# Stacked attention and feed-forward layers over 32 batches of tokens

A Trainium2 kernel in raw Bass, and a series of changes to it. Each change is traced through the code, then its result is given.

The kernel keeps the activations of 32 batches in SBUF and runs attention and feed-forward layers over them, one block of engine programs per layer. Within a layer every compute engine walks the same steps `t`, and each step works on batches at several offsets from `t`, so the tensor, scalar, vector and gpsimd engines form a software pipeline. In attention, the tensor engine's projections, transposes and weighted sums pass through a ring of four PSUM banks. Each named fill is counted by `filled` and `emptied` semaphores, kept separately for the scalar and the vector engine that drain it. Scores have PSUM banks of their own, double-buffered SBUF tensors are chosen by `at.n % 2`, and counting semaphores such as `exp_ready`, `inverted`, `divided` and `shifted` order the softmax between engines.

## The inputs

The reference program's inputs, by name, type and shape:

~~~text
x: float32 [32, 128, 128]
ctx_768: float32 [32, 128, 96]
L0_xattn_ln1_g: float32 [128]
L0_xattn_ln1_b: float32 [128]
L0_xattn_Wq1: float32 [128, 1024]
L0_xattn_Wk1: float32 [128, 1024]
L0_xattn_Wv1: float32 [128, 1024]
L0_xattn_Wo1: float32 [1024, 128]
L0_xattn_bo1: float32 [128]
L0_xattn_ln2_g: float32 [128]
L0_xattn_ln2_b: float32 [128]
L0_xattn_Wq2: float32 [128, 1024]
L0_xattn_Wk2: float32 [96, 1024]
L0_xattn_Wv2: float32 [96, 1024]
L0_xattn_Wo2: float32 [1024, 128]
L0_xattn_bo2: float32 [128]
L0_xattn_ln3_g: float32 [128]
L0_xattn_ln3_b: float32 [128]
L0_xattn_Wp: float32 [128, 1024]
L0_xattn_bp: float32 [1024]
L0_xattn_Wf2: float32 [512, 128]
L0_xattn_bf2: float32 [128]
L1_xattn_Wq: float32 [128, 128]
L1_xattn_bq: float32 [128]
L1_xattn_Wk: float32 [96, 128]
L1_xattn_bk: float32 [128]
L1_xattn_Wv: float32 [96, 128]
L1_xattn_bv: float32 [128]
L1_xattn_Wo: float32 [128, 128]
L1_xattn_bo: float32 [128]
L1_xattn_ln_g: float32 [128]
L1_xattn_ln_b: float32 [128]
L1_xattn_W1: float32 [128, 512]
L1_xattn_b1: float32 [512]
L1_xattn_W2: float32 [512, 128]
L1_xattn_b2: float32 [128]
L2_xattn_Wq: float32 [128, 1024]
L2_xattn_Wk: float32 [96, 1024]
L2_xattn_Wv: float32 [96, 1024]
L2_xattn_Wo: float32 [1024, 128]
L2_xattn_bo: float32 [128]
L2_xattn_gamma: float32 [128]
L2_xattn_beta: float32 [128]
L3_xattn_Wq: float32 [128, 128]
L3_xattn_Wk: float32 [128, 96]
L3_xattn_Wv: float32 [128, 96]
L3_xattn_Wo: float32 [128, 128]
L3_xattn_bo: float32 [128]
~~~

## The kernel

This version passes the check below. Parts that the changes do not touch are left out, as marked.

~~~python
from contextlib import ExitStack
import concourse.bass as bass
from concourse import mybir
FP32 = mybir.dt.float32
ALU = mybir.AluOpType
ACT = mybir.ActivationFunctionType
AX = mybir.AxisListType
BATCHES, TOKENS, DIM = 32, 128, 128
CTX = 96
HEADS = 16
WIDE = 64
NARROW = DIM // HEADS
INNER = HEADS * WIDE
EPS = 1e-5
FF_HIDDEN = 4 * DIM
BANK = 512
START_COUNT = 10
SLOT_HEADS = 8
class At:
    def __init__(self, n, i=None):
        self.n, self.i = n, i
    def plus(self, k):
        return At(self.n + k, self.i)
# ... lines 24 to 28 left out
    def index(self):
        return self.times(1)
class Ring:
    BANKS = 4
    def __init__(self, order, steps, batches, other_orders):
        self.batches = batches
        self.nth, self.fill, self.at_fill = {}, {}, []
# ... lines 36 to 50 left out
    def bank(self, name, at):
        return self.fill[name, at.n] % self.BANKS
    def before(self, name, at):
# ... lines 54 to 57 left out
        return engine, (base if at.i is None else at.i * self.per_step[engine] + base)
def pipeline(engine, step, first, last, steady_first, steady_last, before_loop=lambda: None):
    count = (steady_last - steady_first + 1) // 2 * 2
    for t in range(first, steady_first):
# ... lines 62 to 67 left out
    for t in range(steady_first + count, last + 1):
        step(At(t))
def keep_clock(nc, to, ident, count):
    for _ in range(count):
        nc.tensor.matmul(to, ident[:, :], ident[:, :], start=True, stop=True)
def build(nc, a, out):
    ctx = ExitStack()
    with ctx:
        def sb(name, shape):
            return ctx.enter_context(nc.sbuf_tensor(name, shape, FP32))
        def sem(name):
            return ctx.enter_context(nc.semaphore(name))
# ... lines 80 to 83 left out
        W = {}
# ... lines 85 to 99 left out
        bp = sb("bp", [128, 8])
        b1 = sb("b1", [128, 4])
        norm = {n: (sb(f"{n}_g", [DIM, 1]), sb(f"{n}_b", [DIM, 1])) for n in ("ln1", "ln2", "ln3", "L1_ln", "L2_ln")}
        bias = {n: sb(f"bias_{n}", [128, DIM]) for n in ("L0a", "L0b", "L0ff", "L1", "L1ff", "L2", "L3")}
        minus_half = sb("minus_half", [128, 1])
        eps = sb("eps", [128, 1])
        consts_ready = sem("consts_ready")
        mask_ready = sem("mask_ready")
        ctx_bank_full = sem("ctx_bank_full")
        ctx_bank_copied = {"dve": sem("ctx_bank_copied_dve"), "act": sem("ctx_bank_copied_act")}
        w3_bank_full = sem("w3_bank_full")
        early = BATCHES // 4
        groups = ("x_early", "x", "ctx", "ln1", "L0a_qk", "L0a", "L0b", "L0ff", "L1", "L2", "L3")
        loaded = {g: sem(f"loaded_{g}") for g in groups}
        stored = sem("stored")
        loads = dict.fromkeys(loaded, 0)
        def load(queue, group, dst, src):
            loads[group] += 16
            queue.dma_start(dst, src).then_inc(loaded[group], 16)
# ... lines 119 to 131 left out
        with nc.Block() as block:
            @block.sync
            def _(sp):
                load(sp, "x_early", x[:, 0:early, :], x_dram[:, 0:early, :])
                load_norm(sp, "ln1", "ln1", "L0_xattn_ln1_g", "L0_xattn_ln1_b")
                for w in ("q", "k"):
                    load(sp, "L0a_qk", W["L0a", w][:, :], a[f"L0_xattn_W{w}1"])
            @block.gpsimd
            def _(pool):
                nc.gpsimd.memset(ident[:, :], 0.0).then_inc(consts_ready, 1)
                pool.wait_ge(consts_ready, 1)
                nc.gpsimd.affine_select(out=ident[:, :], in_=ident[:, :], compare_op=ALU.not_equal, fill=1.0,
                                        base=0, pattern=[[-1, 128]], channel_multiplier=1).then_inc(consts_ready, 1)
                nc.gpsimd.memset(minus_half[:, :], -0.5).then_inc(consts_ready, 1)
                nc.gpsimd.memset(eps[:, :], EPS).then_inc(consts_ready, 1)
                pool.wait_ge(consts_ready, 4)
# ... lines 148 to 180 left out
        with nc.sbuf_tensor("ctx_rows", [TOKENS, BATCHES, CTX], FP32) as ctx_rows:
# ... lines 182 to 188 left out
            with ExitStack() as work:
                banks = work.enter_context(nc.psum_tensor("setup_banks", [128, 8, BANK], FP32))
                block = work.enter_context(nc.Block())
                @block.gpsimd
                def _(pool):
                    nc.gpsimd.memset(ctxT[ones_row:ones_row + 1, :, :], 1.0).then_inc(mask_ready, 1)
                    pool.wait_ge(mask_ready, 1)
                    nc.gpsimd.memset(head_mask[:, :], 1.0).then_inc(mask_ready, 1)
                    steps = 2
                    for lo in (0, 64):
                        for base, sign in ((0, 1), (NARROW - 1, -1)):
                            pool.wait_ge(mask_ready, steps)
                            part = head_mask[lo:lo + 64, :]
                            nc.gpsimd.affine_select(out=part, in_=part, compare_op=ALU.is_ge, fill=0.0, base=base,
                                                    pattern=[[-NARROW * sign, SLOT_HEADS]],
                                                    channel_multiplier=sign).then_inc(mask_ready, 1)
                            steps += 1
                    pool.wait_ge(mask_ready, steps)
                @block.tensor
                def _(pe):
                    pe.wait_ge(loaded["ctx"], 16)
                    for n in range(BATCHES // 4):
                        if n >= 4:
                            pe.wait_ge(ctx_bank_copied["act" if n % 2 else "dve"], (n - 4) // 2 + 1)
                        for k in range(4):
                            last = nc.tensor.transpose(banks[0:CTX, 4 + n % 4, 128 * k:128 * k + 128],
                                                       ctx_rows[:, 4 * n + k, :], ident[:, :])
                        last.then_inc(ctx_bank_full, 1)
                    pe.wait_ge(loaded["L3"], 16 * 5)
                    for n, (w, cols) in enumerate((("q", DIM), ("k", CTX), ("v", CTX), ("o", DIM))):
                        nc.tensor.transpose(banks[0:cols, n, 0:DIM], W["L3", w][:, 0:cols],
                                            ident[:, :]).then_inc(w3_bank_full, 1)
                def copy_ctx(n):
                    return (ctxT[0:CTX, 4 * n:4 * n + 4, :],
                            banks[0:CTX, 4 + n % 4, :].rearrange("p (b t) -> p b t", b=4))
                @block.vector
                def _(dve):
                    for n in range(0, BATCHES // 4, 2):
                        dve.wait_ge(ctx_bank_full, n + 1)
                        nc.vector.tensor_copy(*copy_ctx(n)).then_inc(ctx_bank_copied["dve"], 1)
                    for n, (w, rows) in enumerate((("q", DIM), ("k", CTX), ("v", CTX), ("o", DIM))):
                        dve.wait_ge(w3_bank_full, n + 1)
                        nc.vector.tensor_copy(W["L3", w + "T"][0:rows, :], banks[0:rows, n, 0:DIM])
                @block.scalar
                def _(act):
                    for n in range(1, BATCHES // 4, 2):
                        act.wait_ge(ctx_bank_full, n + 1)
                        nc.scalar.activation(*copy_ctx(n), ACT.Copy).then_inc(ctx_bank_copied["act"], 1)
        attention(nc, "L0b", x, x, ctxT, W["L0b", "q"], W["L0b", "k"], W["L0b", "v"], W["L0b", "o"],
                  ident, minus_half, eps, bias["L0b"], norm["ln2"], head=WIDE, kv_rows=CTX, scale=WIDE ** -0.5,
                  waits=[(loaded["L0b"], loads["L0b"])])
        feed_forward(nc, "L0ff", x, x, wp, wf2, bp, bias["L0ff"], norm["ln3"], ident, minus_half, eps, gated=True,
                     waits=[(loaded["L0ff"], loads["L0ff"])])
        with nc.sbuf_tensor("y", [TOKENS, BATCHES, DIM], FP32) as y:
            attention(nc, "L1", x, y, ctxT, W["L1", "q"], W["L1", "k"], W["L1", "v"], W["L1", "o"],
                      ident, minus_half, eps, bias["L1"], None, head=NARROW, kv_rows=CTX + 1, scale=NARROW ** -0.5,
                      waits=[(loaded["L1"], loads["L1"])], q_bias=bq, head_mask=head_mask)
            feed_forward(nc, "L1ff", x, y, w1, w2, b1, bias["L1ff"], norm["L1_ln"], ident, minus_half, eps, gated=False,
                         waits=[(loaded["L1"], loads["L1"])])
        attention(nc, "L2", x, x, ctxT, W["L2", "q"], W["L2", "k"], W["L2", "v"], W["L2", "o"],
                  ident, minus_half, eps, bias["L2"], norm["L2_ln"], head=WIDE, kv_rows=CTX, scale=1.0,
                  out_scale=WIDE ** -0.5, waits=[(loaded["L2"], loads["L2"])])
        attention(nc, "L3", x, x, ctxT, W["L3", "qT"], W["L3", "kT"], W["L3", "vT"], W["L3", "oT"],
                  ident, minus_half, eps, bias["L3"], None, head=NARROW, kv_rows=CTX, scale=NARROW ** -0.5,
                  waits=[(loaded["L3"], loads["L3"])], head_mask=head_mask, store=(out_dram, stored))
def attention(nc, layer, x, dst, ctxT, wq, wk, wv, wo, ident, minus_half, eps, bias_o, norm, *, head, kv_rows,
# ... lines 255 to 277 left out
    GROUP = 4
    QUAD = DIM // 4
    SKEW = QUAD + NARROW
    def here(at, lag):
        return 0 <= at.n + lag < BATCHES
    with ExitStack() as ctx:
        def sb(name, shape):
            return ctx.enter_context(nc.sbuf_tensor(f"{layer}_{name}", shape, FP32))
        def sem(name):
            return ctx.enter_context(nc.semaphore(f"{layer}_{name}"))
# ... lines 288 to 316 left out
        scores = ctx.enter_context(nc.psum_tensor(f"{layer}_scores", [TOKENS, 2, 2, GROUP, TOKENS], FP32))
        ring_banks = ctx.enter_context(nc.psum_tensor(f"{layer}_ring", [128, Ring.BANKS, BANK], FP32))
# ... lines 319 to 344 left out
        def bank(name, at):
            return ring_banks[:, ring.bank(name, at), :]
        def await_filled(engine, name, at):
            engine.wait_ge(filled[ring.engine[name]], ring.count(name, at))
        def await_emptied(engine, name, at):
            engine.wait_ge(emptied[ring.engine[name]], ring.count(name, at))
        def steps(engine, step):
            def before_loop():
                if late_x:
                    engine.wait_ge(*late_x)
            pipeline(engine, step, first, last, steady_first, steady_last, before_loop)
# ... lines 356 to 358 left out
        def _(pe):
            idle_bank = scores[:, 0, 0, 0, :]
            keep_clock(nc, idle_bank, ident, START_COUNT)
            for semaphore, value in tensor_waits or waits:
                pe.wait_ge(semaphore, value)
            def start_fill(name, at):
# ... lines 365 to 368 left out
            def filled_by(instruction, name):
                instruction.then_inc(filled[ring.engine[name]], 1)
            def score(at, s):
                p = at.n % 2
                if wide:
                    await_emptied(pe, f"q{s}", at)
                    await_emptied(pe, f"k{s}", at)
                else:
                    pe.wait_ge(keys_apart, at.times(1, 1))
                if at.n >= 1 and s == 1:
                    pe.wait_ge(shifted, at.times(1, 0))
                for i in range(GROUP if wide else 1):
                    for r in range(2):
                        if at.n >= 1 and s == 0 and i == 0:
                            pe.wait_ge(exp_ready[0], at.times(2, r - 1))
                        part = slice(half_rows * r, half_rows * (r + 1))
                        if wide:
                            c = GROUP * s + i
                            to, q, k = scores[:, s, r, i, :], qT[part, p, c, :], kT[part, p, c, :]
                        else:
                            to, q = scores[:, s, r, :, :], qT[part, p, :]
                            k = k_apart[part, p, GROUP * s:GROUP * (s + 1), :]
                        last = nc.tensor.matmul(to, q, k, start=True, stop=True, tile_position=(half_rows * r, 0))
                last.then_inc(scores_full[s], 1)
            def transpose_probs(at, n):
                s, r = divmod(n, 2)
                if r == 0:
                    if wide:
                        pe.wait_ge(divided, at.times(2, s + 1))
                    else:
                        pe.wait_ge(exp_ready[s], at.times(2, 2) if s == 0 else at.times(1, 1))
                to = start_fill(f"T{n}", at)
                for i in range(GROUP):
                    last = nc.tensor.transpose(to[:, TOKENS * i:TOKENS * (i + 1)], slot_probs(at, s)[:, GROUP * r + i, :],
                                               ident[:, :])
                filled_by(last, f"T{n}")
# ... lines 405 to 414 left out
            def kv_source(at):
                return (hT if self_attention else cT)[0:kv_rows, at.n % 2, :]
            def queries_keys(at, n):
                if n == 0:
                    await_emptied(pe, "hT", at)
                    await_kv_source(at)
                if wide:
                    project_T(f"q{n}", at, wq, hT[:, at.n % 2, :], DIM, n)
                    project_T(f"k{n}", at, wk, kv_source(at), kv_rows, n)
                else:
                    to = start_fill("qk", at)
                    nc.tensor.matmul(to[:, 0:TOKENS], wq[:, :], hT[:, at.n % 2, :], start=True, stop=True)
                    filled_by(nc.tensor.matmul(to[:, TOKENS:2 * TOKENS], wk[0:kv_rows, :], kv_source(at),
                                               start=True, stop=True), "qk")
            def values(at, n):
                if late_weights and at.n == 0 and n == 0:
                    pe.wait_ge(*late_weights)
                to = start_fill(f"v{n}", at)
                cols = BANK if wide else DIM
                filled_by(nc.tensor.matmul(to[:, 0:cols], kv_source(at), wv[0:kv_rows, cols * n:cols * (n + 1)],
                                           start=True, stop=True), f"v{n}")
            def weigh_wide(at, s):
                if s == 0:
                    await_emptied(pe, last_v, at)
                await_emptied(pe, f"T{2 * s + 1}", at)
                to = start_fill(f"PV{s}", at)
                for i in range(GROUP):
                    for r in range(2):
                        h = 2 * (GROUP * s + i) + r
                        last = nc.tensor.matmul(to[WIDE * r:WIDE * (r + 1), TOKENS * i:TOKENS * (i + 1)],
                                                v[:, at.n % 2, WIDE * h:WIDE * (h + 1)],
                                                probsT[:, SLOT_HEADS * s + GROUP * r + i, :],
                                                start=True, stop=True, tile_position=(0, WIDE * r))
                filled_by(last, f"PV{s}")
# ... lines 449 to 460 left out
            def transpose_inverses(at):
                pe.wait_ge(inv_wide_ready, at.times(1, 1))
                filled_by(nc.tensor.transpose(start_fill("iT", at)[:, 0:TOKENS],
                                              inv_wide[:, at.n % 2, :, :].rearrange("p h d -> p (h d)"),
                                              ident[:, :]), "iT")
            def transpose_h(at):
                pe.wait_ge(rows_h_ready, at.times(1, 1))
                filled_by(nc.tensor.transpose(start_fill("hT", at)[:, 0:TOKENS], rows_h[:, :], ident[:, :]), "hT")
            def project_out(at):
                await_emptied(pe, "PV0", at)
                to = start_fill("Wo", at)
                pieces = chunks if wide else 1
                for c in range(pieces):
                    if c == GROUP:
                        await_emptied(pe, "PV1", at)
                    w = wo[:, c, :] if wide else wo[:, :]
                    last = nc.tensor.matmul(to[:, 0:DIM], oT[:, c, :], w, start=c == 0, stop=c == pieces - 1)
                filled_by(last, "Wo")
            def wide_step(t):
                before_last = here(t, 1) and not here(t, 2)
                if here(t, 1):
                    score(t.plus(1), 0)
                if before_last:
                    score(t.plus(1), 1)
                if here(t, -1) and here(t, 1):
                    project_out(t.plus(-1))
                if here(t, 0):
                    transpose_probs(t, 0)
                    transpose_probs(t, 1)
                if here(t, -1) and not here(t, 1):
                    project_out(t.plus(-1))
                if here(t, 2):
                    queries_keys(t.plus(2), 0)
                if here(t, 0):
                    weigh_wide(t, 0)
                if here(t, 1) and not before_last:
                    score(t.plus(1), 1)
                if here(t, 0):
                    transpose_probs(t, 2)
                    transpose_probs(t, 3)
                if here(t, 2):
                    queries_keys(t.plus(2), 1)
                if here(t, 1):
                    values(t.plus(1), 0)
                    values(t.plus(1), 1)
                if here(t, 3):
                    transpose_h(t.plus(3))
                if here(t, 0):
                    weigh_wide(t, 1)
            def narrow_step(t):
                if here(t, 1) and here(t, -1):
                    score(t.plus(1), 0)
                if here(t, -1):
                    weigh_narrow(t.plus(-1))
                if t.n in (-1, 0):
                    queries_keys(t.plus(2), 0)
                    if t.n == -1:
                        keep_clock(nc, idle_bank, ident, START_COUNT)
                    score(t.plus(1), 0)
                if here(t, 3):
                    transpose_h(t.plus(3))
                if here(t, 2) and t.n not in (-1, 0):
                    queries_keys(t.plus(2), 0)
                if here(t, 0):
                    transpose_probs(t, 0)
                    transpose_probs(t, 1)
                if here(t, -1):
                    project_out(t.plus(-1))
                if here(t, 1):
                    score(t.plus(1), 1)
                if here(t, 0):
                    transpose_probs(t, 2)
                    transpose_probs(t, 3)
                if here(t, 1):
                    values(t.plus(1), 0)
                if here(t, 0):
                    transpose_inverses(t)
            steps(pe, wide_step if wide else narrow_step)
        @block.scalar
        def _(act):
            nc.scalar.activation(table_loader[:, :], eps[:, :], ACT.Exp)
            def copied(to, src):
                nc.scalar.activation(to, src, ACT.Copy).then_inc(emptied["act"], 1)
            def exponentiate_0(at, r):
                if r == 0:
                    act.wait_ge(neg_max_ready, at.times(1, 1))
                    if at.n >= 1:
                        act.wait_ge(inverted[0], at.times(1, 0))
                for i in range(GROUP):
                    n = GROUP * r + i
                    done = nc.scalar.activation(slot_probs(at, 0)[:, n, :], scores[:, 0, r, i, :], ACT.Exp, scale=scale,
                                                bias=neg_max[:, n:n + 1], accum_out=sums[:, r, 0, i:i + 1])
                done.then_inc(exp_ready[0], 1)
            def exponentiate_1(at):
                act.wait_ge(shifted, at.times(1, 1))
                nc.scalar.activation(slot_probs(at, 1), slot_probs(at, 1), ACT.Exp, scale=scale).then_inc(exp_ready[1], 1)
            def projections(at, n):
                p = at.n % 2
                if wide:
                    for name, to in ((f"q{n}", qT), (f"k{n}", kT)):
                        await_filled(act, name, at)
                        copied(to[:, p, 4 * n:4 * n + 4, :].rearrange("p c t -> p (c t)"), bank(name, at))
                else:
                    await_filled(act, "qk", at)
                    if at.n >= 2:
                        act.wait_ge(keys_apart, at.times(1, -1))
                    src = bank("qk", at)
                    if q_bias is None:
                        nc.scalar.activation(qT[:, p, :], src[:, 0:TOKENS], ACT.Copy)
                    else:
                        nc.scalar.activation(qT[:, p, :], src[:, 0:TOKENS], ACT.Identity, bias=q_bias[:, :])
                    copied(kT[:, p, :], src[:, TOKENS:2 * TOKENS])
            def values(at):
                if wide:
                    for n in range(2):
                        await_filled(act, f"v{n}", at)
                        copied(v[:, at.n % 2, BANK * n:BANK * (n + 1)], bank(f"v{n}", at))
                else:
                    if at.n == 0:
                        act.wait_ge(v_cleared, 1)
                    await_filled(act, "v0", at)
                    copied(v[:, at.n % 2, :, :].rearrange("p g (j k) -> p g j k", k=SKEW)[:, :, :, 0:NARROW],
                           bank("v0", at)[:, 0:DIM].rearrange("p (g j d) -> p g j d", j=4, d=NARROW))
            def turned_probs(at, n):
                await_filled(act, f"T{n}", at)
                copied(probsT[:, GROUP * n:GROUP * (n + 1), :].rearrange("p h t -> p (h t)"), bank(f"T{n}", at))
            def wide_step(t):
                before_last = here(t, 1) and not here(t, 2)
                if here(t, 0):
                    turned_probs(t, 0)
                    turned_probs(t, 1)
                if here(t, 2):
                    projections(t.plus(2), 0)
                if here(t, 1):
                    exponentiate_0(t.plus(1), 0)
                if before_last:
                    exponentiate_0(t.plus(1), 1)
                if here(t, 0):
                    turned_probs(t, 2)
                    turned_probs(t, 3)
                if here(t, 1) and not before_last:
                    exponentiate_0(t.plus(1), 1)
                if here(t, 2):
                    projections(t.plus(2), 1)
                if before_last:
                    exponentiate_1(t.plus(1))
                if here(t, 1):
                    values(t.plus(1))
                if here(t, 1) and not before_last:
                    exponentiate_1(t.plus(1))
            def narrow_step(t):
                if here(t, 2):
                    projections(t.plus(2), 0)
                if here(t, 1):
                    exponentiate_0(t.plus(1), 0)
                if here(t, 0):
                    turned_probs(t, 0)
                    turned_probs(t, 1)
                if here(t, 1):
                    exponentiate_0(t.plus(1), 1)
                if here(t, 0):
                    turned_probs(t, 2)
                    turned_probs(t, 3)
                if here(t, 1):
                    values(t.plus(1))
                if here(t, 0):
                    await_filled(act, "iT", t)
                    copied(invT[:, :], bank("iT", t)[:, 0:TOKENS])
                if here(t, 1):
                    exponentiate_1(t.plus(1))
            steps(act, wide_step if wide else narrow_step)
        @block.vector
        def _(dve):
            for semaphore, value in waits:
                dve.wait_ge(semaphore, value)
            def statistics(at):
                p = at.n % 2
                nc.vector.bn_stats(stats[:, p, :], x[:, at.index, :]).then_inc(stats_ready, 1)
                dve.wait_ge(stats_ready, at.times(1, 1))
                nc.vector.memset(wait_carrier[:, :], 0.0)
                nc.vector.bn_aggr(moments[:, p, :], stats[:, p, :]).then_inc(moments_ready, 1)
            def normalise(at):
                p = at.n % 2
# ... lines 644 to 651 left out
            def row_maxima(at, s):
                dve.wait_ge(scores_full[s], at.times(1, 1))
                nc.vector.tensor_reduce(row_max[:, s, :], slot(s), AX.X, ALU.max).then_inc(max_ready[s], 1)
                dve.wait_ge(max_ready[s], at.times(1, 1))
            def negate_maxima(at):
# ... lines 657 to 670 left out
            def invert(at, s):
                if s == 0:
                    dve.wait_ge(exp_ready[0], at.times(2, 2))
                else:
                    dve.wait_ge(sum_ready, at.times(1, 1))
                if wide and at.n >= 1:
                    dve.wait_ge(divided, at.times(2, s - 1))
                nc.vector.reciprocal(inv_sum[:, :, s, :], sums[:, :, s, :]).then_inc(inverted[s], 1)
            def repeat_inverses(at):
                dve.wait_ge(inverted[1], at.times(1, 1))
# ... lines 681 to 683 left out
            def weighted_wide(at, s):
                await_filled(dve, f"PV{s}", at)
                nc.vector.tensor_copy(oT[:, GROUP * s:GROUP * (s + 1), :].rearrange("p c t -> p (c t)"),
                                      bank(f"PV{s}", at)).then_inc(emptied["dve"], 1)
# ... lines 688 to 692 left out
            def turned_h(at):
                await_filled(dve, "hT", at)
                src = bank("hT", at)[:, 0:TOKENS]
                if norm is None:
                    nc.vector.tensor_copy(hT[:, at.n % 2, :], src).then_inc(emptied["dve"], 1)
                else:
                    nc.vector.tensor_scalar(hT[:, at.n % 2, :], src, norm[0][:, :], norm[1][:, :],
                                            ALU.mult, ALU.add).then_inc(emptied["dve"], 1)
            def finish(at):
# ... lines 702 to 707 left out
                src = bank("Wo", at)[:, 0:DIM]
                if out_scale == 1.0:
                    done = nc.vector.tensor_tensor(dst[:, at.index, :], src, plus, ALU.add)
                else:
                    done = nc.vector.scalar_tensor_tensor(dst[:, at.index, :], src, out_scale, plus,
                                                          ALU.mult, ALU.add)
                done.then_inc(emptied["dve"], 1)
            def wide_step(t):
                before_last = here(t, 1) and not here(t, 2)
                invert_early = before_last or t.n == -1
                if here(t, 1):
                    row_maxima(t.plus(1), 0)
                    negate_maxima(t.plus(1))
                if here(t, -1) and here(t, 1):
                    finish(t.plus(-1))
                if here(t, 0):
                    add_up(t)
                    invert(t, 1)
                if here(t, -1) and not here(t, 1):
                    finish(t.plus(-1))
                if here(t, 4):
                    statistics(t.plus(4))
                if before_last:
                    row_maxima(t.plus(1), 1)
                if here(t, 0):
                    weighted_wide(t, 0)
                if here(t, 3):
                    normalise(t.plus(3))
                if here(t, 1) and not before_last:
                    row_maxima(t.plus(1), 1)
                if invert_early:
                    invert(t.plus(1), 0)
                if here(t, 1):
                    subtract_maxima(t.plus(1))
                if here(t, 3):
                    turned_h(t.plus(3))
                if here(t, 0):
                    weighted_wide(t, 1)
                if here(t, 1) and not invert_early:
                    invert(t.plus(1), 0)
            def narrow_step(t):
                if here(t, 1):
                    row_maxima(t.plus(1), 0)
                    negate_maxima(t.plus(1))
                if here(t, -1):
                    weighted_narrow(t.plus(-1))
                if here(t, 3):
                    turned_h(t.plus(3))
                if t.n == -2:
                    nc.vector.memset(v[:, :, :, :], 0.0).then_inc(v_cleared, 1)
                if here(t, 0):
                    add_up(t)
                    invert(t, 1)
                    repeat_inverses(t)
                if here(t, -1):
                    finish(t.plus(-1))
                if here(t, 1):
                    row_maxima(t.plus(1), 1)
                    subtract_maxima(t.plus(1))
                    invert(t.plus(1), 0)
            steps(dve, wide_step if wide else narrow_step)
        @block.gpsimd
        def _(pool):
# ... lines 771 to 785 left out
            def add_bias(at):
# ... lines 787 to 790 left out
                nc.gpsimd.tensor_tensor(x_bias[:, at.n % 2, :], x[:, at.index, :], bias_o[:, :],
                                        ALU.add).then_inc(x_bias_ready, 1)
            def stage_context(at):
                if at.n >= 2:
                    await_filled(pool, last_v, at.plus(-2))
                nc.gpsimd.tensor_copy(cT[0:kv_rows, at.n % 2, :],
                                      ctxT[0:kv_rows, at.index, :]).then_inc(cT_ready, 1)
            def set_keys_apart(at):
                p = at.n % 2
                await_emptied(pool, "qk", at)
                nc.gpsimd.tensor_tensor(k_apart[:, p, :, :],
                                        kT[:, p, :].unsqueeze(1).to_broadcast([128, SLOT_HEADS, TOKENS]),
                                        head_mask[:, :].unsqueeze(2).to_broadcast([128, SLOT_HEADS, TOKENS]),
                                        ALU.mult).then_inc(keys_apart, 1)
            def divide(at, s):
                pool.wait_ge(inverted[s], at.times(1, 1))
                to = slot_probs(at, s).rearrange("p (r i) k -> p r i k", r=2)
                nc.gpsimd.tensor_tensor(to, to, inv_sum[:, :, s, :].unsqueeze(3)
                                        .to_broadcast([TOKENS, 2, GROUP, TOKENS]), ALU.mult).then_inc(divided, 1)
            def step(t):
                if wide and here(t, 0):
                    divide(t, 1)
                if norm is not None and here(t, 4):
                    inverse_deviation(t.plus(4))
                if norm is None and here(t, 3):
                    copy_rows(t.plus(3))
                if not self_attention and here(t, 3) and not here(t, 1):
                    stage_context(t.plus(3))
                if not wide and here(t, 2):
                    set_keys_apart(t.plus(2))
                if residual and here(t, 1):
                    add_bias(t.plus(1))
                if wide and t.n == -1:
                    divide(t.plus(1), 0)
                if not self_attention and here(t, 3) and here(t, 1):
                    stage_context(t.plus(3))
                if wide and here(t, 1) and t.n != -1:
                    divide(t.plus(1), 0)
            steps(pool, step)
        if store is not None:
            @block.sync
            def _(sp):
                out_dram, stored = store
                for b in range(BATCHES):
                    await_emptied(sp, "Wo", At(b))
                    sp.dma_start(out_dram[:, b, :], dst[:, b, :]).then_inc(stored, 16)
                sp.wait_ge(stored, 16 * BATCHES)
def feed_forward(nc, layer, x, src, w_in, w_out, b_in, bias_out, norm, ident, minus_half, eps, *, gated, waits):
    SIZE = 2
    GROUPS = BATCHES // SIZE
    CHUNKS = FF_HIDDEN // 128
    add_src = src is not x
    def here(at, lag):
        return 0 <= at.n + lag < GROUPS
    with ExitStack() as ctx:
        def sb(name, shape):
            return ctx.enter_context(nc.sbuf_tensor(f"{layer}_{name}", shape, FP32))
        def sem(name):
            return ctx.enter_context(nc.semaphore(f"{layer}_{name}"))
# ... lines 850 to 860 left out
        in_banks = ctx.enter_context(nc.psum_tensor(f"{layer}_in", [128, 4, BANK], FP32))
        out_banks = ctx.enter_context(nc.psum_tensor(f"{layer}_out", [128, 2, BANK], FP32))
        turn_banks = ctx.enter_context(nc.psum_tensor(f"{layer}_turn", [128, 2, BANK], FP32))
# ... lines 864 to 879 left out
        block = ctx.enter_context(nc.Block())
        def steps(engine, step):
            pipeline(engine, step, -3, GROUPS - 1, 2, GROUPS - 4)
        def gate_bank(c):
# ... lines 884 to 887 left out
        def _(pe):
# ... lines 889 to 916 left out
            def contract(at):
# ... lines 918 to 925 left out
                last.then_inc(out_full, 1)
            def step(t):
                if t.n == -1:
                    transpose_rows(t.plus(2))
# ... lines 930 to 937 left out
        def _(act):
            nc.scalar.activation(table_loader[:, :], eps[:, :], ACT.Gelu)
            for semaphore, value in waits:
                act.wait_ge(semaphore, value)
            def activate(at):
                for c in range(CHUNKS):
                    act.wait_ge(gate_full, at.times(CHUNKS, c + 1))
                    if gated:
                        if at.n > 0 or c >= 2:
                            act.wait_ge(hidden_ready, at.times(CHUNKS, c - 1))
                        nc.scalar.activation(gelu[:, c % 2, :], gate_bank(c), ACT.Gelu,
                                             bias=b_in[:, CHUNKS + c:CHUNKS + c + 1]).then_inc(gelu_ready, 1)
                    else:
                        if at.n >= 2:
                            act.wait_ge(out_full, at.times(1, -1))
                        nc.scalar.activation(hidden[:, at.n % 2, c, :], gate_bank(c), ACT.Gelu,
                                             bias=b_in[:, c:c + 1]).then_inc(hidden_ready, 1)
            def step(t):
                if here(t, 1):
                    activate(t.plus(1))
            steps(act, step)
        @block.vector
        def _(dve):
            for semaphore, value in waits:
                dve.wait_ge(semaphore, value)
            def statistics(at):
                for k in range(SIZE):
                    if k == 0 and at.n >= 2:
                        dve.wait_ge(rstd_ready, at.times(1, -1))
                    nc.vector.bn_stats(stats[:, at.n % 2, k, :], src[:, at.times(SIZE, k), :]).then_inc(stats_ready, 1)
                for k in range(SIZE):
                    if k == 0:
                        dve.wait_ge(stats_ready, at.times(SIZE, SIZE))
                        nc.vector.memset(wait_carrier[:, :], 0.0)
                    nc.vector.bn_aggr(moments[:, at.n % 2, k, :], stats[:, at.n % 2, k, :]).then_inc(moments_ready, 1)
            def normalise(at):
                dve.wait_ge(moments_ready, at.times(SIZE, SIZE))
                dve.wait_ge(rstd_ready, at.times(1, 1))
                if at.n >= 1:
                    dve.wait_ge(turned, at.times(1, 0))
                for k in range(SIZE):
                    nc.vector.tensor_scalar(rows_h[:, k, :], src[:, at.times(SIZE, k), :],
                                            moments[:, at.n % 2, k, 0:1], rstd[:, at.n % 2, k:k + 1], ALU.subtract, ALU.mult).then_inc(rows_ready, 1)
            def scale_turned(at):
                dve.wait_ge(turned, at.times(1, 1))
                nc.vector.tensor_scalar(hT[:, at.n % 2, :], turn_banks[:, at.n % 2, 0:SIZE * TOKENS], norm[0][:, :], norm[1][:, :],
                                        ALU.mult, ALU.add).then_inc(hT_ready, 1)
            def gate(at):
                for c in range(CHUNKS):
                    dve.wait_ge(value_full, at.times(CHUNKS, c + 1))
                    dve.wait_ge(gelu_ready, at.times(CHUNKS, c + 1))
                    nc.vector.scalar_tensor_tensor(hidden[:, at.n % 2, c, :], value_bank(c),
                                                   b_in[:, c:c + 1], gelu[:, c % 2, :], ALU.add,
                                                   ALU.mult).then_inc(hidden_ready, 1)
            def finish(at):
                dve.wait_ge(out_full, at.times(1, 1))
                dve.wait_ge(base_ready, at.times(SIZE, SIZE))
                nc.vector.tensor_tensor(x[:, bass.ds(at.times(SIZE), SIZE), :],
                                        out_banks[:, at.n % 2, 0:SIZE * DIM].rearrange("p (k d) -> p k d", k=SIZE),
                                        base[:, at.n % 2, :, :], ALU.add).then_inc(out_added, 1)
            def step(t):
                if t.n in (-2, -1):
                    statistics(t.plus(3))
                if here(t, 2):
                    normalise(t.plus(2))
                if t.n == -1:
                    scale_turned(t.plus(2))
                if gated and here(t, 1):
                    gate(t.plus(1))
                if here(t, 2) and t.n != -1:
                    scale_turned(t.plus(2))
                if here(t, 3) and t.n not in (-2, -1):
                    statistics(t.plus(3))
                if here(t, 0):
                    finish(t)
            steps(dve, step)
        @block.gpsimd
        def _(pool):
            for semaphore, value in waits:
                pool.wait_ge(semaphore, value)
            def inverse_deviation(at):
                pool.wait_ge(moments_ready, at.times(SIZE, SIZE))
                p = at.n % 2
                if at.n >= 2:
                    pool.wait_ge(rows_ready, at.times(SIZE, -SIZE))
                nc.gpsimd.tensor_tensor(var_eps[:, p, :], moments[:, p, :, 1],
                                        eps[:, :].to_broadcast([TOKENS, SIZE]), ALU.add).then_inc(var_ready, 1)
                pool.wait_ge(var_ready, at.times(1, 1))
                nc.gpsimd.tensor_tensor(rstd[:, p, :], var_eps[:, p, :], minus_half[:, :].to_broadcast([TOKENS, SIZE]),
                                        ALU.pow).then_inc(rstd_ready, 1)
            def residual(at):
                if at.n >= 2:
                    pool.wait_ge(out_added, at.times(1, -1))
                for k in range(SIZE):
                    row = base[:, at.n % 2, k, :]
                    if add_src:
                        nc.gpsimd.tensor_tensor(row, x[:, at.times(SIZE, k), :], src[:, at.times(SIZE, k), :],
                                                ALU.add).then_inc(base_sum, 1)
                        pool.wait_ge(base_sum, at.times(SIZE, k + 1))
                        nc.gpsimd.tensor_tensor(row, row, bias_out[:, :], ALU.add).then_inc(base_ready, 1)
                    else:
                        nc.gpsimd.tensor_tensor(row, x[:, at.times(SIZE, k), :], bias_out[:, :],
                                                ALU.add).then_inc(base_ready, 1)
            def step(t):
                if here(t, 3):
                    inverse_deviation(t.plus(3))
                if here(t, 1):
                    residual(t.plus(1))
            steps(pool, step)
def kernel(**inputs):
# ... lines 1048 to 1053 left out
    for name in inputs:
        value = _np.ascontiguousarray(inputs[name])
        arrays[f"in_{name}"] = value
        aps[name] = nc.dram_tensor(f"in_{name}", value.shape, _mybir.dt.from_np(value.dtype),
                                   kind="ExternalInput").ap()
    result = nc.dram_tensor("out_x", (BATCHES, TOKENS, DIM), _mybir.dt.float32, kind="ExternalOutput").ap()
# ... lines 1060 to 1063 left out
~~~

## The check

Each version is built for the chip and then run in the instruction-level simulator with its race detector on. The run must end, and the outputs must be finite and agree with the reference within bounds. A version can fail by a data race (a PSUM bank conflict among them), a semaphore race, a deadlock, NaN or inf, wrong values, a read of memory that it has not written, or a refusal by the build. The simulator fills memory that was never written with NaN and refuses most reads of bytes that still belong to an earlier tile.

## Change 1, to the kernel above

~~~diff
--- before.py
+++ after.py
@@ -106,7 +106,7 @@
         consts_ready = sem("consts_ready")
         mask_ready = sem("mask_ready")
         ctx_bank_full = sem("ctx_bank_full")
-        ctx_bank_copied = {"dve": sem("ctx_bank_copied_dve"), "act": sem("ctx_bank_copied_act")}
+        ctx_bank_copied = sem("ctx_bank_copied")
         w3_bank_full = sem("w3_bank_full")
         early = BATCHES // 4
         groups = ("x_early", "x", "ctx", "ln1", "L0a_qk", "L0a", "L0b", "L0ff", "L1", "L2", "L3")
@@ -209,7 +209,7 @@
                     pe.wait_ge(loaded["ctx"], 16)
                     for n in range(BATCHES // 4):
                         if n >= 4:
-                            pe.wait_ge(ctx_bank_copied["act" if n % 2 else "dve"], (n - 4) // 2 + 1)
+                            pe.wait_ge(ctx_bank_copied, n - 3)
                         for k in range(4):
                             last = nc.tensor.transpose(banks[0:CTX, 4 + n % 4, 128 * k:128 * k + 128],
                                                        ctx_rows[:, 4 * n + k, :], ident[:, :])
@@ -225,7 +225,9 @@
                 def _(dve):
                     for n in range(0, BATCHES // 4, 2):
                         dve.wait_ge(ctx_bank_full, n + 1)
-                        nc.vector.tensor_copy(*copy_ctx(n)).then_inc(ctx_bank_copied["dve"], 1)
+                        if n:
+                            dve.wait_ge(ctx_bank_copied, n)
+                        nc.vector.tensor_copy(*copy_ctx(n)).then_inc(ctx_bank_copied, 1)
                     for n, (w, rows) in enumerate((("q", DIM), ("k", CTX), ("v", CTX), ("o", DIM))):
                         dve.wait_ge(w3_bank_full, n + 1)
                         nc.vector.tensor_copy(W["L3", w + "T"][0:rows, :], banks[0:rows, n, 0:DIM])
@@ -233,7 +235,8 @@
                 def _(act):
                     for n in range(1, BATCHES // 4, 2):
                         act.wait_ge(ctx_bank_full, n + 1)
-                        nc.scalar.activation(*copy_ctx(n), ACT.Copy).then_inc(ctx_bank_copied["act"], 1)
+                        act.wait_ge(ctx_bank_copied, n)
+                        nc.scalar.activation(*copy_ctx(n), ACT.Copy).then_inc(ctx_bank_copied, 1)
         attention(nc, "L0b", x, x, ctxT, W["L0b", "q"], W["L0b", "k"], W["L0b", "v"], W["L0b", "o"],
                   ident, minus_half, eps, bias["L0b"], norm["ln2"], head=WIDE, kv_rows=CTX, scale=WIDE ** -0.5,
                   waits=[(loaded["L0b"], loads["L0b"])])
@@ -714,7 +717,6 @@
                 done.then_inc(emptied["dve"], 1)
             def wide_step(t):
                 before_last = here(t, 1) and not here(t, 2)
-                invert_early = before_last or t.n == -1
                 if here(t, 1):
                     row_maxima(t.plus(1), 0)
                     negate_maxima(t.plus(1))
@@ -735,7 +737,7 @@
                     normalise(t.plus(3))
                 if here(t, 1) and not before_last:
                     row_maxima(t.plus(1), 1)
-                if invert_early:
+                if before_last:
                     invert(t.plus(1), 0)
                 if here(t, 1):
                     subtract_maxima(t.plus(1))
@@ -743,7 +745,7 @@
                     turned_h(t.plus(3))
                 if here(t, 0):
                     weighted_wide(t, 1)
-                if here(t, 1) and not invert_early:
+                if here(t, 1) and not before_last:
                     invert(t.plus(1), 0)
             def narrow_step(t):
                 if here(t, 1):
@@ -820,11 +822,9 @@
                     set_keys_apart(t.plus(2))
                 if residual and here(t, 1):
                     add_bias(t.plus(1))
-                if wide and t.n == -1:
-                    divide(t.plus(1), 0)
                 if not self_attention and here(t, 3) and here(t, 1):
                     stage_context(t.plus(3))
-                if wide and here(t, 1) and t.n != -1:
+                if wide and here(t, 1):
                     divide(t.plus(1), 0)
             steps(pool, step)
         if store is not None:
@@ -996,7 +996,7 @@
                                         out_banks[:, at.n % 2, 0:SIZE * DIM].rearrange("p (k d) -> p k d", k=SIZE),
                                         base[:, at.n % 2, :, :], ALU.add).then_inc(out_added, 1)
             def step(t):
-                if t.n in (-2, -1):
+                if here(t, 3):
                     statistics(t.plus(3))
                 if here(t, 2):
                     normalise(t.plus(2))
@@ -1006,8 +1006,6 @@
                     gate(t.plus(1))
                 if here(t, 2) and t.n != -1:
                     scale_turned(t.plus(2))
-                if here(t, 3) and t.n not in (-2, -1):
-                    statistics(t.plus(3))
                 if here(t, 0):
                     finish(t)
             steps(dve, step)
~~~

The change merges the two `ctx_bank_copied` semaphores into one with cross-engine waits, drops the first-step special order of `invert` and `divide`, and always runs feed-forward `statistics` before `normalise`. Two things are to be checked: whether each `ctx_bank_copied` value identifies the banks already copied, and whether `statistics` overwrites only `stats` and `moments` slots whose readers have finished.

The vector engine copies even `n` and the scalar engine odd `n`, eight copies in all. Copy `n` first waits for `ctx_bank_copied` at `n`; only copy 0, excused by `if n:`, waits for no other copy. Copy 0 makes the value 1, copy 1 makes it 2, and so on to 8. The copies are one chain, so value `n - 3` means that copies 0 to `n - 4` are complete. Transpose group `n` writes bank `4 + n % 4`, last read by copy `n - 4`, which `pe.wait_ge(ctx_bank_copied, n - 3)` covers.

`statistics(t.plus(3))` uses slot n % 2 for n = t + 3, while `normalise(t.plus(2))` reads the other slot. The slot's former group is n - 2. Its gpsimd reader fills `var_eps` before `rstd`, so `dve.wait_ge(rstd_ready, at.times(1, -1))`, value n - 1, covers it.

That `rstd` needs moments from vector step t - 2, so no circle forms. `invert(t.plus(1), 0)` still runs once per batch. At t = -1 `divide(0, 0)` now follows `stage_context(2)`, whose wait for the value fill of batch 0 needs no inverse.

Verdict: it passes the check.

Result: the version passed the check.

## Change 2, to the kernel above

~~~diff
--- before.py
+++ after.py
@@ -477,23 +477,21 @@
                     last = nc.tensor.matmul(to[:, 0:DIM], oT[:, c, :], w, start=c == 0, stop=c == pieces - 1)
                 filled_by(last, "Wo")
             def wide_step(t):
-                before_last = here(t, 1) and not here(t, 2)
+                ending = not here(t, 2)
                 if here(t, 1):
                     score(t.plus(1), 0)
-                if before_last:
-                    score(t.plus(1), 1)
-                if here(t, -1) and here(t, 1):
+                if here(t, -1):
                     project_out(t.plus(-1))
                 if here(t, 0):
                     transpose_probs(t, 0)
                     transpose_probs(t, 1)
-                if here(t, -1) and not here(t, 1):
-                    project_out(t.plus(-1))
                 if here(t, 2):
                     queries_keys(t.plus(2), 0)
-                if here(t, 0):
+                if ending and here(t, 1):
+                    score(t.plus(1), 1)
+                if here(t, 0) and here(t, 1):
                     weigh_wide(t, 0)
-                if here(t, 1) and not before_last:
+                if not ending and here(t, 1):
                     score(t.plus(1), 1)
                 if here(t, 0):
                     transpose_probs(t, 2)
@@ -505,6 +503,8 @@
                     values(t.plus(1), 1)
                 if here(t, 3):
                     transpose_h(t.plus(3))
+                if here(t, 0) and not here(t, 1):
+                    weigh_wide(t, 0)
                 if here(t, 0):
                     weigh_wide(t, 1)
             def narrow_step(t):
~~~

The change reorders the tensor engine's `wide_step` near the end of the batches, moving `project_out`, the final `score` of slot 1 and the last `weigh_wide(t, 0)`. Two things are to be checked: whether the new order of `Wo`, `T0` to `T3` and `PV0` fills agrees with the banks and counts of `ring`, and whether the final `score(t.plus(1), 1)` completes without a circular wait.

Only step 31 changes its fills. `T0`, `T1`, `Wo` of batch 30, `PV0`, `T2`, `T3`, `PV1` becomes `Wo`, `T0` to `T3`, `PV0`, `PV1`. `ring.bank` looks up `self.fill[name, at.n]`, by name and batch. The exchanged pairs, `Wo` with `T0` and `T1`, `PV0` with `T2` and `T3`, lie at most two fills apart, and with `BANKS = 4` a bank returns only every fourth fill, so none shares a bank. Counts are kept per draining engine: the scalar engine still meets `T0` to `T3`, the vector engine `Wo`, `PV0`, `PV1`, each in the old sequence.

`ending and here(t, 1)` holds only at t = 30. There `score(t.plus(1), 1)` waits for `shifted` at 31 and for `q1` and `k1` of batch 31, all produced in step 29. `Wo` of batch 29, whose `PV0` and `PV1` vector step 29 empties, now precedes it. So do `T0` and `T1` of batch 30, which wait for `divided` at 61, fed by `invert(30, 0)` at the end of vector step 29.

The vector engine awaits this score in `row_maxima(t.plus(1), 1)` of step 30, after `invert(t, 1)` has released `T2`. Nothing the score needs stands behind that wait, so no circle closes.

Verdict: it passes the check.

Result: the version passed the check.

## Change 3, on top of change 1

~~~diff
--- before.py
+++ after.py
@@ -508,22 +508,21 @@
                     values(t.plus(1), 1)
                 if here(t, 3):
                     transpose_h(t.plus(3))
+                if here(t, 0) and not here(t, 1):
+                    weigh_wide(t, 0)
                 if here(t, 0):
                     weigh_wide(t, 1)
             def narrow_step(t):
-                if here(t, 1) and here(t, -1):
+                if here(t, 1) and here(t, 0):
                     score(t.plus(1), 0)
                 if here(t, -1):
                     weigh_narrow(t.plus(-1))
-                if t.n in (-1, 0):
-                    queries_keys(t.plus(2), 0)
-                    if t.n == -1:
-                        keep_clock(nc, idle_bank, ident, START_COUNT)
-                    score(t.plus(1), 0)
                 if here(t, 3):
                     transpose_h(t.plus(3))
-                if here(t, 2) and t.n not in (-1, 0):
+                if here(t, 2):
                     queries_keys(t.plus(2), 0)
+                if here(t, 1) and not here(t, 0):
+                    score(t.plus(1), 0)
                 if here(t, 0):
                     transpose_probs(t, 0)
                     transpose_probs(t, 1)
~~~

The change adds a `weigh_wide(t, 0)` call for the last batch before `weigh_wide(t, 1)`, and gives `narrow_step` one order for `transpose_h` and `queries_keys`, with `score` moved and without `keep_clock`. Two things are to be checked: whether `hT` and `qk` fills in this order respect the banks of `ring`, and whether the `PV0` fills of every batch raise `filled["dve"]` by what `ring.count` assumes.

At t = -1 and t = 0 of `narrow_step`, `hT` of batch t + 3 and `qk` of batch t + 2 exchange places. They are neighbouring fills, so with `BANKS = 4` their banks differ. `hT` is drained through `emptied["dve"]` and `qk` through `emptied["act"]`, so each engine's count order stays. This place holds.

The vector engine drains four fills per batch, `hT`, `PV0`, `PV1` and `Wo`, 128 in all. The old `weigh_wide(t, 0)` before `transpose_probs(t, 2)`, under `if here(t, 0):` alone, remains. At t = 31, `here(t, 1)` is false, so the added call fills `PV0` of batch 31 again: 129 fills.

The second call asks for the same name and batch, so its waits are those the first call passed before `weighted_wide(31, 0)` could read. `T2` and `T3`, issued between, wait for `divided` at 64, fed by `invert(31, 1)`, which precedes that read. Nothing holds the second matmuls until the vector engine's `tensor_copy` has left the bank. The PSUM page makes such a write against a read in one bank and quadrant a collision. The refill's increment, the 127th, also releases `PV1`'s reader early, but it comes only with the refill's last matmul.

Verdict: it fails with a data race.

Result: the version failed with a data race.

~~~text
PsumBankConflict: PSUM bank conflict (core 0): PE WRITE(L0a_ring) and the earlier DVE READ(L0a_ring) both use PSUM bank 7, partitions 0-31, and nothing orders them: the earlier instruction is DVE instruction #478 and engine PE is only synchronized with DVE instructions through #476. Two engines may not access one 2048-byte PSUM bank within the same 32-partition quadrant at the same time, reads included and whether or not their bytes overlap (here partitions 0-127 on DVE and 0-63 on PE): the bank is one single-ported RAM per partition and the hardware does not arbitrate. On trn2 the NEFF runs to completion and NRT reports TRAINIUM_NC_ERROR_TYPE_PSUM_COLLISION (NRT_EXEC_COMPLETED_WITH_ERR, code 1004), a colliding read can return corrupted data and a colliding Activation or DVE write is mostly dropped; measured for every pairing of a PE write, an Activation read or write and a DVE read or write in one block, clean across quadrants and across banks. Order the two with a semaphore wait, or put them on different banks. (neuron-cc's scheduler fences such pairs, in a pass concourse does not run; Tile serializes the accesses to each PSUM bank.)
[cut]
~~~
